# A change to a kernel

A Trainium2 kernel in raw Bass. Each change is traced through the code before it is run; then its result is given, and at the end why.

## The inputs

From the reference program:

~~~python
kernel_name = 'mk_adaln_ffn_d1_seqx_r2_2e9d1d'
~~~

The reference program's inputs, by name, type and shape:

~~~text
x: float32 [8, 512, 2048]
itok_B_0_23: int32 [8]
L0_cond_W: float32 [2048, 2048]
L0_cond_b: float32 [2048]
L0_cond_lora_As: float32 [32, 2048, 16]
L0_cond_lora_Bs: float32 [32, 16, 2048]
L0_ffn_route_w: float32 [8, 2048]
L0_ffn_A: float32 [8, 16, 2048]
L0_ffn_Bw: float32 [8, 2048, 16]
~~~

## The kernel

This version passes the check below. Lines that stand in the diff are not repeated here, as marked.

~~~python
from contextlib import ExitStack
import concourse.bass as bass
from concourse import mybir
ALU = mybir.AluOpType
ACT = mybir.ActivationFunctionType
AX_X = mybir.AxisListType.X
F32 = mybir.dt.float32
F32R = mybir.dt.float32r
I32 = mybir.dt.int32
P = 128
GROUP = 32
NGROUPS = P // GROUP
def adaln_ffn(nc, xT, slot_of, W, PT, bias, loraA, loraB, BwT, outT):
    NB, NQ, _, PC, T = xT.shape
    C = NQ * PC
    NP2 = C // 2
    NWB, NWH, _, WO, WI = W.shape
    E = 8
    R = 16
    ER = E * R
# ... lines 21 to 29 stand in the diff
    SRING = 4
    NWP = NWB * NWH
    PT_PARTS = [(0, 2), (2, 4), (4, 8), (8, 12), (12, 16)]
    NPT = len(PT_PARTS)
    OPEN = NWB // 2
    ORDER = [(blk, part) for part in range(NWH) for blk in range(OPEN)] + [
        (blk, part) for blk in range(OPEN, NWB) for part in range(NWH)]
    DONE = [max(n for n in range(NWP) if ORDER[n][0] == blk) + 1 for blk in range(NWB)]
    NPIECES = NB * NQ
    assert ER == P and WI == 2 * P and NWB == NP2 and NB * R == P and BIAS_ROW < GROUP
    ctx = ExitStack()
    with ctx:
        def sb(name, shape, dt=F32, scope=ctx):
            return scope.enter_context(nc.sbuf_tensor(name, shape, dt))
        def psum(name, shape):
            return ctx.enter_context(nc.psum_tensor(name, shape, F32))
        def sem(name):
            return ctx.enter_context(nc.semaphore(name))
        phase1 = ExitStack()
        w_ring = sb("w_ring", [P, WRING, WO, WI], F32, phase1)
        phase1.close()
        x_hi = sb("x_hi", [P, SRING, 2, T], F32R)
        x_lo = sb("x_lo", [P, SRING, 2, T], F32R)
        assert WRING == 2 * SRING and WO * WI == 2 * T
# ... lines 54 to 78 stand in the diff
        m_lo = sb("m_lo", [P, C, ER], F32R)
        ext = [sb(f"ext{i}", [P, C, GROUP]) for i in range(2)]
# ... lines 81 to 107 stand in the diff
        d_w = [sem(f"d_w{i}") for i in range(WRING)]
# ... lines 109 to 122 stand in the diff
        def x_landed(eng, k):
            eng.wait_ge(d_x[k % XRING], 16 * (k // XRING + 1))
        def x_pair(u, j):
# ... lines 126 to 138 stand in the diff
            if blk == 3:
                return [(bank_r, 6, 1), (bank_l, 7, 1)]
            return [(bank_out[blk % 2], 2 * blk, 2)]
        M_LOTS = [sum(len(w_banks(b)) for b in range(blk + 1)) for blk in range(NWB)]
        def out_banks(u, j):
            nt = UNITS[u][2]
            if nt == T:
                return bank_out[j % 2][:, :, :]
            return bank_out[j // 2 % 2][:, j % 2, :].rearrange("p (i t) -> p i t", i=2)
        def pairs_added(u, j):
            if UNITS[u][2] == T:
                return NP2 * u + j - 1
            if UNITS[u - 1][2] == T and j < 4:
                return NP2 * u - 1 + j // 2
            return NP2 * u + j - 3
        block = ctx.enter_context(nc.Block())
        @block.sync
        def _(sp):
            def load_w(n):
                if n >= WRING:
                    sp.wait_ge(t_w, n - WRING + 1)
                blk, part = ORDER[n]
                if n == 0:
                    sp.dma_start(w_ring[:, 0, 0:WO // 2, :], W[blk, part, :, 0:WO // 2, :]).then_inc(d_w_first, 16)
                    sp.dma_start(w_ring[:, 0, WO // 2:WO, :], W[blk, part, :, WO // 2:WO, :]).then_inc(d_w[0], 16)
                else:
                    sp.dma_start(w_ring[:, n % WRING, :, :], W[blk, part]).then_inc(d_w[n % WRING], 16)
            def load_x(k):
                slot = k % XRING
# ... lines 168 to 174 stand in the diff
                sp.wait_ge(v_out, (k + 1) * (PC // 2))
                sp.dma_start(outT[k // NQ, k % NQ], x_ring[:, k % XRING, :, :]).then_inc(d_out[k % XRING], 16)
            for n in range(NWP):
                load_w(n)
                if n in (1, 3, 5):
                    k = 2 + n // 2
                    c0, c1 = PT_PARTS[k]
                    sp.dma_start(pt[:, c0:c1, :], PT[:, c0:c1, :]).then_inc(d_pt[k], 16)
                if n == 7:
                    sp.dma_start(bias_sb[:, :], bias).then_inc(d_bias, 16)
                if n == BW_AT:
                    sp.dma_start(bw_raw, BwT).then_inc(d_bw, 16)
                if n >= NWP - 4 * NQ and n % 4 == 3:
                    load_x((n - NWP + 4 * NQ) // 4)
            for k in range(NQ, XRING):
                load_x(k)
            LAG = 2
            LAST = NPIECES - NQ
            for k in range(LAST):
                store(k)
                if k >= LAG and k - LAG + XRING < NPIECES:
                    load_x(k - LAG + XRING)
            for u in range(NB - 1, NU):
                b, t0, nt = UNITS[u]
                for j in range(NP2):
                    sp.wait_ge(v_out, NP2 * u + j + 1)
                    q, c = 2 * j // PC, 2 * j % PC
                    sp.dma_start(outT[b, q, :, c:c + 2, t0:t0 + nt], x_pair(u, j)).then_inc(d_last, 16)
            for s in range(XRING):
                sp.wait_ge(d_out[s], 16 * len(range(s, LAST, XRING)))
# ... lines 205 to 230 stand in the diff
                if u == 2:
                    pool.wait_ge(d_la, 16 * (NB - 2))
# ... lines 233 to 254 stand in the diff
                c0, c1 = PT_PARTS[k]
                act.dma_start(pt[:, c0:c1, :], PT[:, c0:c1, :]).then_inc(d_pt[k], 16)
            act.dma_start(slots[:, :], slot_of).then_inc(d_slots, 16)
            act.wait_ge(d_slots, 16)
            slot = [act.value_load(slots[0:1, b:b + 1], min_val=0, max_val=NSLOTS - 1) for b in range(NB)]
            def load_a(b0, b1):
                for b in range(b0, b1):
                    act.dma_start(la[:, b, :, :].rearrange("p c r -> p (c r)"),
                                  loraA[bass.ds(slot[b], 1), :, :].rearrange("s p n -> p (s n)")).then_inc(
                                      d_la0 if b < 2 else d_la, 16)
            def copy(out, in_, done):
                act.activation(out, in_, ACT.Copy).then_inc(done, 1)
            def m_block(n):
                act.wait_ge(t_w, DONE[n])
                for bank, c, k in w_banks(n):
                    sums = bank[:, :, 0:PN] if k == 2 else bank[:, 0:PN].unsqueeze(1)
                    copy(m_hi[:, c:c + k, :], sums[:, :, E:PN], a_m)
# ... lines 272 to 292 stand in the diff
                m_block(n)
            def split_hi(u, j):
                b, _, nt = UNITS[u]
                g = NP2 * u + j
                if u == 0 and j < SRING:
                    act.wait_ge(t_w, NWP - WRING + j + 1)
                elif g >= SRING:
                    act.wait_ge(t_main, g - SRING + 1)
                x_landed(act, NQ * b + 2 * j // PC)
                copy(x_hi[:, g % SRING, :, 0:nt], x_pair(u, j), a_xhi)
            for j in range(SRING):
# ... lines 304 to 336 stand in the diff
                dve.tensor_tensor(out, a, b, ALU.subtract).then_inc(done, 1)
            def m_block(n):
                for i, (bank, c, k) in enumerate(w_banks(n)):
                    sums = bank[:, :, 0:PN] if k == 2 else bank[:, 0:PN].unsqueeze(1)
                    dve.wait_ge(a_m, 3 * (M_LOTS[n] - len(w_banks(n)) + i + 1))
                    sub(m_lo[:, c:c + k, :], sums[:, :, E:PN], m_hi[:, c:c + k, :], v_m)
            dve.memset(warm[:, :], 0.0).then_inc(v_warm, 1)
            dve.wait_ge(d_bias, 16)
            for c in range(C):
                for k in range(NPT):
                    if c == PT_PARTS[k][0]:
                        dve.wait_ge(d_pt[k], 16)
                if c == 0:
                    dve.tensor_scalar(pb_sum[0][:, :], pt[:, 0, :], bias_sb[:, 0:1], None, ALU.mult).then_inc(v_pb, 1)
                else:
                    dve.wait_ge(v_pb, c)
# ... lines 353 to 371 stand in the diff
                m_block(n)
            def split_lo(u, j):
                nt = UNITS[u][2]
                g = NP2 * u + j
                if u == 0 and j < SRING:
                    dve.wait_ge(t_w, NWP - SRING + j + 1)
                elif g >= SRING:
# ... lines 379 to 430 stand in the diff
                dve.tensor_tensor(x, out_banks(u, j), x, ALU.add).then_inc(v_out, 1)
            dve.wait_ge(g_const, CONSTS)
            for j in range(SRING):
# ... lines 434 to 449 stand in the diff
                weigh_lo(u)
                if u >= 1:
                    for j in range(NP2 - HELD[u] + 1, NP2):
                        add_x(u - 1, j)
            for j in range(NP2):
                add_x(NU - 1, j)
        @block.tensor
        def _(pe):
            mm = pe.matmul
            def w_piece(n):
                blk, part = ORDER[n]
                if part == 0 and blk >= OPEN:
                    pe.wait_ge(v_m, M_LOTS[blk - OPEN if blk < OPEN + 2 else blk - 2])
                halves = ((0, WO // 2), (WO // 2, WO)) if n == 0 else ((0, WO),)
                for o0, o1 in halves:
                    if o1 == WO:
                        pe.wait_ge(d_w[n % WRING], 16 * (n // WRING + 1))
                    else:
                        pe.wait_ge(d_w_first, 16)
                    for i in range(2):
                        bank = w_banks(blk)[i][0][:, 0:PN] if len(w_banks(blk)) == 2 else w_banks(blk)[0][0][:, i, 0:PN]
                        for o in range(o0, o1):
                            k = part * WO + o
                            for p in range(NPT):
                                if blk == 0 and i == 0 and k == PT_PARTS[p][0]:
                                    pe.wait_ge(d_pt[p], 16)
                            last = mm(bank, w_ring[:, n % WRING, o, i * P:(i + 1) * P],
                                      pt[:, k, :], start=(k == 0), stop=(k == C - 1))
                last.then_inc(t_w, 1)
            pe.wait_ge(v_warm, 1)
            for _ in range(WARM_UP):
                mm(bank_h[:, :], warm[:, 0:P], warm[:, :], start=True, stop=True)
            for n in range(BP_AT):
                w_piece(n)
            pe.wait_ge(g_lb, 1)
            pe.wait_ge(v_m, M_LOTS[OPEN - 1])
            for c in range(C):
                last = mm(bank_l[:, 0:PN], lb_cols[:, c, :, :].rearrange("p b r -> p (b r)"), pt[:, c, :],
                          start=(c == 0), stop=(c == C - 1))
# ... lines 489 to 505 stand in the diff
                if u == 0 and j < 2:
                    pe.wait_ge(v_m, M_LOTS[-1])
                else:
                    pe.wait_ge(v_out, pairs_added(u, j))
                if u == 0 and j == 0:
                    pe.wait_ge(v_bw, 1)
                if j == 0:
                    pe.wait_ge(v_whlo, u + 1)
                hi, lo = wh_hi[u % 2][:, 0:nt], wh_lo[u % 2][:, 0:nt]
                for i in range(2):
                    o = slice((2 * j + i) * P, (2 * j + i + 1) * P)
                    out = out_banks(u, j)[:, i, :]
                    mm(out, bw_hi[:, o], hi, start=True, stop=False)
# ... lines 519 to 529 stand in the diff
                        if c % PC == 0:
                            x_landed(pe, NQ * b + c // PC)
                        if u == 0 and c % 2 == 0:
                            pe.wait_ge(a_m, 3 * M_LOTS[c // 2])
                        last = mm(bank_e[g * GROUP:(g + 1) * GROUP, 0:nt], ext[u % 2][:, c, :], x_pair(u, c // 2)[:, c % 2, :],
# ... lines 535 to 541 stand in the diff
                for j in range(NP2):
                    g = NP2 * u + j
                    pe.wait_ge(v_xlo, g + 1)
                    for i in range(2):
                        c = 2 * j + i
                        hi, lo = x_hi[:, g % SRING, i, 0:nt], x_lo[:, g % SRING, i, 0:nt]
                        mm(h, m_hi[:, c, :], hi, start=(c == 0), stop=False)
                        mm(h, m_hi[:, c, :], lo, start=False, stop=False)
                        last = mm(h, m_lo[:, c, :], hi, start=False, stop=(c == C - 1))
                    last.then_inc(t_main, 1)
                    if j == LOG_AT:
# ... lines 553 to 569 stand in the diff
            for j in range(NP2):
                out_pair(NU - 1, j)
def kernel(x, itok_B_0_23, L0_cond_W, L0_cond_b, L0_cond_lora_As, L0_cond_lora_Bs, L0_ffn_route_w, L0_ffn_A, L0_ffn_Bw):
    import numpy as np
    import concourse.bacc as bacc
    from concourse.bass_utils import run_bass_kernel_spmd
    x, slot_of, W, bias, loraA, loraB, route_w, A, Bw = (np.asarray(a) for a in (
        x, itok_B_0_23, L0_cond_W, L0_cond_b, L0_cond_lora_As, L0_cond_lora_Bs, L0_ffn_route_w, L0_ffn_A, L0_ffn_Bw))
    nb, t, d = x.shape
    dout, din = W.shape
    nslots, _, r = loraA.shape
    e = route_w.shape[0]
    c, pc, wblock, wo = d // P, 4, 2 * P, 4
    arrays = {
        "xT": x.reshape(nb, t, c // pc, pc, P).transpose(0, 2, 4, 3, 1),
        "slot_of": slot_of.reshape(1, nb),
        "W": W.reshape(dout // (wo * P), wo, P, din // wblock, wblock).transpose(3, 0, 2, 1, 4),
        "PT": np.concatenate([route_w, A.reshape(e * r, dout)]).reshape(e * r + e, dout // P, P).transpose(2, 1, 0),
        "bias": bias.reshape(dout // P, P).T,
        "loraA": loraA.reshape(nslots, c, P, r).transpose(0, 2, 1, 3).reshape(nslots, P, c * r),
        "loraB": loraB.reshape(nslots, r, dout // P, P).transpose(0, 3, 2, 1).reshape(nslots, P, dout // P * r),
        "BwT": Bw.transpose(0, 2, 1).reshape(e * r, dout),
    }
    arrays = {name: np.ascontiguousarray(a) for name, a in arrays.items()}
    nc = bacc.Bacc("TRN2", target_bir_lowering=False, num_devices=1)
    ins = [nc.dram_tensor(name, a.shape, mybir.dt.from_np(a.dtype), kind="ExternalInput").ap() for name, a in arrays.items()]
    outT = nc.dram_tensor("outT", arrays["xT"].shape, F32, kind="ExternalOutput").ap()
    adaln_ffn(nc, *ins, outT)
    got = run_bass_kernel_spmd(nc, [arrays], core_ids=[0]).results[0]["outT"]
    return np.ascontiguousarray(got.transpose(0, 4, 1, 3, 2).reshape(nb, t, d))
~~~

## The check

Each version is built for the chip and then run in the instruction-level simulator with its race detector on. The run must end, and the outputs must be finite and agree with the reference within bounds. A version can fail by a data race, a semaphore race, a deadlock, NaN or inf, wrong values, a read of memory that it has not written, or a refusal by the build. The simulator fills memory that was never written with NaN and refuses most reads of bytes that still belong to an earlier tile.

## Change 1, to the kernel above

~~~diff
--- before.py
+++ after.py
@@ -21,9 +21,7 @@
     PN = ER + E
     SCALING = 32 / R
     NSLOTS = loraA.shape[0]
-    TQ = T // P
     BIAS_ROW = E + R
-    BLK = T // GROUP
     STACK = 3 * GROUP
     XRING = 12
     WRING = 8
@@ -54,25 +52,26 @@
         x_ring = sb("x_ring", [P, XRING, PC, T])
         lb = x_ring[:, 8, :, :].rearrange("p c t -> p (c t)").rearrange("p (b c r) -> p b c r", b=NB, c=C)
         bw_raw = x_ring[:, 9, :, :].rearrange("p c t -> p (c t)")
-        place = x_ring[:, 10, 0:2, :].rearrange("p c t -> p (c t)").rearrange("p (b g j) -> p b g j", b=NB, g=NGROUPS)
         lb_cols = x_ring[:, 11, :, :].rearrange("p c t -> p (c t)").rearrange("p (c b r) -> p c b r", b=NB, c=C)
-        EARLY = range(8, 12)
+        EARLY = (8, 9, 11)
         phase1 = ExitStack()
         pt = sb("pt", [P, C, PN], F32, phase1)
-        g_a = sb("g_a", [P, NB, PN], F32, phase1)
+        g_a = sb("g_a", [GROUP, NB, PN], F32, phase1)
         bp = sb("bp", [P, PN], F32, phase1)
-        gz = sb("gz", [P, PN], F32, phase1)
+        pb = sb("pb", [1, PN], F32, phase1)
         warm = sb("warm", [P, T], mybir.dt.bfloat16, phase1)
-        z_route = sb("z_route", [P, PN], F32, phase1)
-        to_bias_row = sb("to_bias_row", [P, NGROUPS, GROUP], F32, phase1)
-        spread0 = sb("spread0", [P, E, R], F32, phase1)
+        ones = sb("ones", [P, 1], F32, phase1)
+        beats0 = sb("beats0", [P, E, R], F32, phase1)
         phase1.close()
-        e_part = sb("e_part", [GROUP, NGROUPS, T])
-        logt = sb("logt", [GROUP, BLK, GROUP])
+        e_top = sb("e_top", [2 * GROUP, T])
+        e_two = sb("e_two", [2 * GROUP, T])
+        e_odd = sb("e_odd", [GROUP, T])
+        e_sum = sb("e_sum", [GROUP, T])
         wh_hi = [sb(f"wh_hi{i}", [P, T], F32R) for i in range(2)]
         wh_lo = [sb(f"wh_lo{i}", [P, T], F32R) for i in range(2)]
-        h_sb = sb("h_sb", [P, T])
-        assert C * PN + NB * PN + 3 * PN + 2 * P + T // 2 <= 10 * T, "the second lot covers the first"
+        wh = sb("wh", [P, T])
+        w_sb = sb("w_sb", [P, T])
+        assert C * PN + NB * PN + 2 * PN + P + 1 + T // 2 <= 10 * T, "the second lot covers the first"
         pb_sum = [sb(f"pb_sum{i}", [P, PN]) for i in range(2)]
         bias_sb = sb("bias_sb", [P, C])
         m_hi = sb("m_hi", [P, C, ER], F32R)
@@ -81,27 +80,23 @@
         la = sb("la", [P, NB, C, R])
         bw_hi = sb("bw_hi", [P, C * P], F32R)
         bw_lo = sb("bw_lo", [P, C * P], F32R)
-        g_st = sb("g_st", [P, NB, PN], F32R)
-        e_bias = sb("e_bias", [GROUP, 1])
+        g_st = sb("g_st", [STACK, NB, 3, ER], F32R)
+        g_h, g_own, g_rival = g_a[:, :, E:PN], g_a[:, :, 0:E].unsqueeze(3).broadcast_to([GROUP, NB, E, R]), (
+            g_a[:, :, 0:E].unsqueeze(2).broadcast_to([GROUP, NB, R, E]))
+        G_PARTS = ((0, g_h, lambda ap: ap), (1, g_own, lambda ap: ap.rearrange("p b (e r) -> p b e r", e=E)),
+                   (2, g_rival, lambda ap: ap.rearrange("p b (r e) -> p b r e", e=E)))
+        e_bias = sb("e_bias", [2 * GROUP, 1])
         e_st = sb("e_st", [STACK, T], F32R)
         slots = sb("slots", [1, NB], I32)
-        prefer = sb("prefer", [GROUP, E])
-        top = sb("top", [GROUP, BLK])
-        top_split = sb("top_split", [GROUP, BLK, 2], F32R)
-        is_top = sb("is_top", [GROUP, BLK, E])
-        score = sb("score", [GROUP, BLK, E])
-        best = sb("best", [GROUP, BLK])
-        one_hot = sb("one_hot", [GROUP, BLK, E])
-        spread = sb("spread", [P, ER], F32R)
-        w_tok = sb("w_tok", [GROUP, BLK, GROUP])
-        w_rows = sb("w_rows", [GROUP, T])
-        w_er = sb("w_er", [P, T], F32R)
+        beats = sb("beats", [P, ER], F32R)
+        all_beaten = sb("all_beaten", [P, 1])
+        logits = sb("logits", [P, T])
+        ahead = sb("ahead", [P, T], F32R)
         bank_e = psum("bank_e", [P, T])
         bank_h = psum("bank_h", [P, T])
         bank_r = psum("bank_r", [P, T])
         bank_l = psum("bank_l", [P, T])
         bank_out = [psum(f"bank_out{i}", [P, 2, T]) for i in range(2)]
-        g_banks = [(bank_e, 0, 3), (bank_h, 3, 6), (bank_r, 6, NB)]
         d_slots, d_bias, d_bw, d_lb, d_la0, d_la = (sem(n) for n in ("d_slots", "d_bias", "d_bw", "d_lb", "d_la0", "d_la"))
         d_pt = [sem(f"d_pt{i}") for i in range(NPT)]
         d_w_first = sem("d_w_first")
@@ -109,14 +104,15 @@
         d_x = [sem(f"d_x{i}") for i in range(XRING)]
         d_out = [sem(f"d_out{i}") for i in range(XRING)]
         d_last = sem("d_last")
+        d_g = sem("d_g")
         g_zero, g_const, g_lb, g_ext = sem("g_zero"), sem("g_const"), sem("g_lb"), sem("g_ext")
-        g_sum = sem("g_sum")
-        t_pb, t_bp, t_g, t_w = (sem(n) for n in ("t_pb", "t_bp", "t_g", "t_w"))
-        t_ext, t_main, t_log, t_stack, t_route, t_out = (sem(n) for n in ("t_ext", "t_main", "t_log", "t_stack", "t_route", "t_out"))
-        a_spread, a_bp, a_ghi, a_bw, a_m = (sem(n) for n in ("a_spread", "a_bp", "a_ghi", "a_bw", "a_m"))
-        a_xhi, a_e, a_ehi, a_w, a_h, a_wh = (sem(n) for n in ("a_xhi", "a_e", "a_ehi", "a_w", "a_h", "a_wh"))
-        v_warm, v_pb, v_gz, v_g, v_glo, v_elo, v_bw, v_m, v_xlo, v_top, v_route, v_wh, v_whlo, v_out = (
-            sem(n) for n in ("v_warm", "v_pb", "v_gz", "v_g", "v_glo", "v_elo", "v_bw", "v_m", "v_xlo", "v_top", "v_route", "v_wh", "v_whlo", "v_out"))
+        t_pb, t_bp, t_w = (sem(n) for n in ("t_pb", "t_bp", "t_w"))
+        t_ext, t_main, t_log, t_rival, t_stack, t_count, t_out = (
+            sem(n) for n in ("t_ext", "t_main", "t_log", "t_rival", "t_stack", "t_count", "t_out"))
+        a_beats, a_bp, a_ghi, a_bw, a_m = (sem(n) for n in ("a_beats", "a_bp", "a_ghi", "a_bw", "a_m"))
+        a_xhi, a_top, a_odd, a_ehi, a_log, a_wh = (sem(n) for n in ("a_xhi", "a_top", "a_odd", "a_ehi", "a_log", "a_wh"))
+        v_warm, v_pb, v_glo, v_bw, v_m, v_xlo, v_two, v_sum, v_elo, v_ahead, v_w, v_wh, v_whlo, v_out = (
+            sem(n) for n in ("v_warm", "v_pb", "v_glo", "v_bw", "v_m", "v_xlo", "v_two", "v_sum", "v_elo", "v_ahead", "v_w", "v_wh", "v_whlo", "v_out"))
         UNITS = [(b, 0, T) for b in range(NB - 1)] + [(NB - 1, t, T // 2) for t in (0, T // 2)]
         NU = len(UNITS)
         HELD = [2] * (NU - 1) + [3]
@@ -126,13 +122,12 @@
             b, t0, nt = UNITS[u]
             k = NQ * b + 2 * j // PC
             return x_ring[:, k % XRING, 2 * j % PC:2 * j % PC + 2, t0:t0 + nt]
-        CONSTS = E + 1 + 1 + NGROUPS + 1 + 2
         WARM_UP = 6
         BW_AT = 19
-        BP_AT, G_AT = 20, 24
-        EHI_AT, ELO_AT, LOG_AT, W_AT = 5, 1, 4, 3
-        SUMS = 3
-        TOPS = 9
+        BP_AT = 20
+        TWO_AT, ODD_AT, SUM_AT, EHI_AT, ELO_AT = 0, 0, 1, 1, 2
+        LOG_AT, AHEAD_AT, COUNT_AT, W_AT = 4, 5, 6, 7
+        CONSTS = 1 + (2 + E - 1) + 1 + (E - 1) + 1
         def w_banks(blk):
             if blk == 2:
                 return [(bank_e, 4, 1), (bank_h, 5, 1)]
@@ -168,7 +163,7 @@
                 if k >= XRING:
                     sp.wait_ge(d_out[slot], 16 * (k // XRING))
                 elif slot in EARLY:
-                    sp.wait_ge(t_g, len(g_banks))
+                    sp.wait_ge(t_bp, 1)
                     sp.wait_ge(v_bw, 1)
                 sp.dma_start(x_ring[:, slot, :, :], xT[k // NQ, k % NQ]).then_inc(d_x[slot], 16)
             def store(k):
@@ -205,26 +200,28 @@
             sp.wait_ge(d_last, 16 * NP2 * (NU - NB + 1))
         @block.gpsimd
         def _(pool):
-            zeroed = (place, to_bias_row[:, :, :], z_route[:, :], e_bias[:, :], spread0[:, :, :], w_tok[:, :, :], w_er[:, :].bitcast(F32),
-                      ext[0][:, :, :], ext[1][:, :, :])
+            zeroed = (e_bias[:, :], g_a[:, :, :], ext[0][:, :, :], ext[1][:, :, :])
             for t in zeroed:
                 pool.memset(t, 0.0).then_inc(g_zero, 1)
-            for e in range(E):
-                pool.memset(prefer[:, e:e + 1], float(E - e)).then_inc(g_const, 1)
-            pool.wait_ge(g_zero, len(zeroed))
-            pool.memset(to_bias_row[:, :, BIAS_ROW:BIAS_ROW + 1], 1.0).then_inc(g_const, 1)
-            def where_zero(ap, value, base, pattern):
-                pool.affine_select(out=ap, in_=ap, compare_op=ALU.not_equal, fill=value, base=base,
-                                   pattern=pattern, channel_multiplier=1).then_inc(g_const, 1)
-            where_zero(place[:, :, :, E:E + R], SCALING, 0, [[-R, NB], [0, NGROUPS], [-1, R]])
-            where_zero(e_bias[:, :], 1.0, -BIAS_ROW, [[0, 1]])
-            for g in range(NGROUPS):
-                if g:
-                    pool.wait_ge(g_const, E + 3 + g)
-                where_zero(z_route[:, 0:E], 1.0, -GROUP * g, [[-1, E]])
-            where_zero(spread0[:, :, :], 1.0, 0, [[-1, E], [0, R]])
-            pool.wait_ge(g_const, CONSTS - 1)
-            where_zero(spread0[:, :, :], 1.0, -E, [[-1, E], [0, R]])
+            pool.memset(ones[:, :], 1.0).then_inc(g_const, 1)
+            pool.memset(beats0[:, :, :], 1.0).then_inc(g_zero, 1)
+            pool.memset(all_beaten[:, :], -0.5).then_inc(g_zero, 1)
+            pool.wait_ge(g_zero, len(zeroed) + 2)
+            def select(ap, keep, value, base, pattern, channel=1):
+                pool.affine_select(out=ap, in_=ap, compare_op=keep, fill=value, base=base,
+                                   pattern=pattern, channel_multiplier=channel).then_inc(g_const, 1)
+            select(e_bias[:, :], ALU.not_equal, 1.0, -BIAS_ROW, [[0, 1]])
+            select(g_a[:, :, 0:E], ALU.not_equal, 1.0, 0, [[0, NB], [-1, E]])
+            select(beats0[:, :, :], ALU.is_ge, 0.0, 0, [[-R, E], [0, R]])
+            pool.wait_ge(g_const, 4)
+            select(beats0[:, :, :], ALU.is_ge, 0.0, -1, [[R + 1, E], [0, R]], -1)
+            for e in range(1, E):
+                pool.wait_ge(g_const, 4 + e)
+                select(beats0[:, 0:e, :], ALU.not_equal, -1.0, -R * e, [[-1, e], [0, R]])
+            for e in range(1, E):
+                if e >= 2:
+                    pool.wait_ge(g_const, 4 + E + e - 2)
+                select(all_beaten[:, :], ALU.is_ge, e - 0.5, R * e - 1, [[0, 1]], -1)
             pool.wait_ge(d_lb, 16 * NB)
             pool.tensor_copy(lb_cols, lb.rearrange("p b c r -> p c b r")).then_inc(g_lb, 1)
             def load_ext(u):
@@ -233,22 +230,9 @@
                 if u >= 2:
                     pool.wait_ge(t_ext, u - 1)
                 pool.tensor_copy(ext[u % 2][:, :, E:E + R], la[:, UNITS[u][0], :, :]).then_inc(g_ext, 1)
-            def add_groups(u):
-                nt = UNITS[u][2]
-                part = e_part[:, :, 0:nt]
-                pool.wait_ge(a_e, NGROUPS * u + 2)
-                pool.tensor_tensor(part[:, 0, :], part[:, 0, :], part[:, 1, :], ALU.add).then_inc(g_sum, 1)
-                pool.wait_ge(a_e, NGROUPS * u + 4)
-                pool.tensor_tensor(part[:, 2, :], part[:, 2, :], part[:, 3, :], ALU.add).then_inc(g_sum, 1)
-                pool.wait_ge(g_sum, SUMS * u + 2)
-                pool.tensor_tensor(part[:, 0, :], part[:, 0, :], part[:, 2, :], ALU.add).then_inc(g_sum, 1)
             pool.wait_ge(d_la0, 16 * 2)
-            load_ext(0)
-            load_ext(1)
             for u in range(NU):
-                add_groups(u)
-                if u + 2 < NU:
-                    load_ext(u + 2)
+                load_ext(u)
         @block.scalar
         def _(act):
             for k in range(2):
@@ -272,21 +256,29 @@
                     for i in range(2):
                         copy(ext[i][:, c:c + k, 0:E], sums[:, :, 0:E], a_m)
             act.wait_ge(g_const, CONSTS)
-            copy(spread[:, :], spread0[:, :, :].rearrange("p e r -> p (e r)"), a_spread)
+            copy(beats[:, :], beats0[:, :, :].rearrange("p e r -> p (e r)"), a_beats)
             for n in range(NWB):
-                if n == 1:
+                if n == 0:
+                    act.wait_ge(t_w, 2)
                     for b in range(NB):
                         act.dma_start(lb[:, b, :, :].rearrange("p c r -> p (c r)"),
                                       loraB[bass.ds(slot[b], 1), :, :].rearrange("s p n -> p (s n)")).then_inc(d_lb, 16)
                     load_a(0, 2)
                 if n == BP_AT // NWH:
                     act.wait_ge(t_bp, 1)
-                    copy(bp[:, :], bank_l[:, 0:PN], a_bp)
-                if n == G_AT // NWH:
+                    act.activation(bp[:, :], bank_l[:, 0:PN], ACT.Copy, scale=float(SCALING)).then_inc(a_bp, 1)
+                    act.wait_ge(t_pb, 1)
+                    copy(pb[:, :], bank_r[0:1, 0:PN], a_bp)
+                    act.wait_ge(a_bp, 2)
+                    for b in range(NB):
+                        act.dma_start(g_a[E:E + R, b, :], bp[b * R:(b + 1) * R, :]).then_inc(d_g, 16)
+                    act.dma_start(g_a[BIAS_ROW:BIAS_ROW + 1, :, :], pb[:, :].unsqueeze(1).broadcast_to([1, NB, PN])).then_inc(d_g, 16)
                     load_a(2, NB)
                 if n == NWB - 1:
-                    act.wait_ge(v_g, len(g_banks))
-                    copy(g_st[:, :, :], g_a[:, :, :], a_ghi)
+                    act.wait_ge(d_g, 16 * (NB + 1))
+                    for k, part, form in G_PARTS:
+                        for i in range(2):
+                            copy(form(g_st[i * GROUP:(i + 1) * GROUP, :, k, :]), part, a_ghi)
                 if n == NWB - 2:
                     act.wait_ge(d_bw, 16)
                     copy(bw_hi[:, :], bw_raw, a_bw)
@@ -304,33 +296,35 @@
                 split_hi(0, j)
             for u, (b, _, nt) in enumerate(UNITS):
                 act.wait_ge(t_ext, u + 1)
-                act.activation(e_part[:, 0, 0:nt], bank_e[0:GROUP, 0:nt], ACT.Identity, bias=e_bias[:, 0:1]).then_inc(a_e, 1)
-                for g in range(1, NGROUPS):
-                    copy(e_part[:, g, 0:nt], bank_e[g * GROUP:(g + 1) * GROUP, 0:nt], a_e)
-                for j in range(SRING, NP2):
-                    split_hi(u, j)
+                if u >= 1:
+                    act.wait_ge(v_two, u)
+                act.activation(e_top[:, 0:nt], bank_e[2 * GROUP:4 * GROUP, 0:nt], ACT.Identity,
+                               bias=e_bias[:, 0:1]).then_inc(a_top, 1)
+                for j in range(NP2):
+                    if j == ODD_AT:
+                        act.wait_ge(v_two, u + 1)
+                        if u >= 1:
+                            act.wait_ge(v_sum, u)
+                        copy(e_odd[:, 0:nt], e_two[GROUP:2 * GROUP, 0:nt], a_odd)
+                    if j < SRING:
+                        split_hi(u, SRING + j)
+                    elif u + 1 < NU:
+                        split_hi(u + 1, j - SRING)
                     if j == EHI_AT:
-                        act.wait_ge(g_sum, SUMS * (u + 1))
+                        act.wait_ge(v_sum, u + 1)
                         if u >= 1:
                             act.wait_ge(t_stack, u)
-                        copy(e_st[0:GROUP, 0:nt], e_part[:, 0, 0:nt], a_ehi)
-                        copy(e_st[2 * GROUP:3 * GROUP, 0:nt], e_part[:, 0, 0:nt], a_ehi)
-                for j in range(SRING):
-                    if j == W_AT:
-                        act.wait_ge(v_route, u + 1)
+                        copy(e_st[0:GROUP, 0:nt], e_sum[:, 0:nt], a_ehi)
+                        copy(e_st[2 * GROUP:3 * GROUP, 0:nt], e_sum[:, 0:nt], a_ehi)
+                    if j == LOG_AT:
+                        act.wait_ge(t_log, u + 1)
                         if u >= 1:
-                            act.wait_ge(t_route, u)
-                        copy(w_er[0:GROUP, 0:nt], w_rows[:, 0:nt], a_w)
-                    if u + 1 < NU:
-                        split_hi(u + 1, j)
-                act.wait_ge(t_main, NP2 * (u + 1))
-                if u >= 1:
-                    act.wait_ge(v_whlo, u)
-                copy(h_sb[:, 0:nt], bank_h[:, 0:nt], a_h)
+                            act.wait_ge(v_w, u)
+                        copy(logits[:, 0:nt], bank_l[:, 0:nt], a_log)
                 act.wait_ge(v_wh, u + 1)
                 if u >= 2:
                     act.wait_ge(t_out, NP2 * (u - 1))
-                copy(wh_hi[u % 2][:, 0:nt], h_sb[:, 0:nt], a_wh)
+                copy(wh_hi[u % 2][:, 0:nt], wh[:, 0:nt], a_wh)
         @block.vector
         def _(dve):
             def sub(out, a, b, done):
@@ -353,19 +347,10 @@
                     dve.scalar_tensor_tensor(out=pb_sum[c % 2][:, :], in0=pt[:, c, :], scalar=bias_sb[:, c:c + 1],
                                              in1=pb_sum[(c - 1) % 2][:, :], op0=ALU.mult, op1=ALU.add).then_inc(v_pb, 1)
             for n in range(NWB):
-                if n == G_AT // NWH:
-                    dve.wait_ge(t_pb, 1)
-                    dve.tensor_tensor(gz[:, :], bank_r[:, 0:PN], z_route[:, :], ALU.add).then_inc(v_gz, 1)
-                    dve.wait_ge(v_gz, 1)
-                    for i, (bank, b0, b1) in enumerate(g_banks):
-                        dve.wait_ge(t_g, i + 1)
-                        sums = bank[:, 0:(b1 - b0) * PN].rearrange("p (b n) -> p b n", n=PN)
-                        dve.tensor_tensor(g_a[:, b0:b1, :], sums, gz[:, :].unsqueeze(1).broadcast_to([P, b1 - b0, PN]),
-                                          ALU.add).then_inc(v_g, 1)
                 if n == NWB - 1:
-                    dve.wait_ge(a_ghi, 1)
-                    low = slice(2 * GROUP, 3 * GROUP)
-                    sub(g_st[low, :, :], g_a[low, :, :], g_st[low, :, :], v_glo)
+                    for k, part, form in G_PARTS:
+                        dve.wait_ge(a_ghi, 2 * k + 1)
+                        sub(form(g_st[2 * GROUP:3 * GROUP, :, k, :]), part, form(g_st[0:GROUP, :, k, :]), v_glo)
                 if n == NWB - 2:
                     dve.wait_ge(a_bw, 1)
                     sub(bw_lo[:, :], bw_raw, bw_hi[:, :], v_bw)
@@ -379,52 +364,47 @@
                     dve.wait_ge(t_main, g - SRING + 1)
                 dve.wait_ge(a_xhi, g + 1)
                 sub(x_lo[:, g % SRING, :, 0:nt], x_pair(u, j), x_hi[:, g % SRING, :, 0:nt], v_xlo)
+            def sum_two(u):
+                nt = UNITS[u][2]
+                dve.wait_ge(a_top, u + 1)
+                if u >= 1:
+                    dve.wait_ge(a_odd, u)
+                dve.tensor_tensor(e_two[:, 0:nt], bank_e[0:2 * GROUP, 0:nt], e_top[:, 0:nt], ALU.add).then_inc(v_two, 1)
+            def sum_all(u):
+                nt = UNITS[u][2]
+                dve.wait_ge(a_odd, u + 1)
+                if u >= 1:
+                    dve.wait_ge(a_ehi, 2 * u)
+                dve.tensor_tensor(e_sum[:, 0:nt], e_two[0:GROUP, 0:nt], e_odd[:, 0:nt], ALU.add).then_inc(v_sum, 1)
             def split_e(u):
                 nt = UNITS[u][2]
                 dve.wait_ge(a_ehi, 2 * u + 1)
                 if u >= 1:
                     dve.wait_ge(t_stack, u)
-                sub(e_st[GROUP:2 * GROUP, 0:nt], e_part[:, 0, 0:nt], e_st[0:GROUP, 0:nt], v_elo)
-            def choose(u):
-                nt = UNITS[u][2]
-                k = nt // GROUP
-                over_e = lambda ap: ap.unsqueeze(2).broadcast_to([GROUP, k, E])
-                seen = logt[:, 0:k, 0:E]
-                hi, lo = top_split[:, 0:k, 0], top_split[:, 0:k, 1]
-                dve.wait_ge(t_log, u + 1)
-                n = TOPS * u
-                dve.transpose(logt[:, 0:k, :].rearrange("p k c -> p (k c)"), bank_l[0:GROUP, 0:nt]).then_inc(v_top, 1)
-                dve.wait_ge(v_top, n + 1)
-                dve.tensor_reduce(top[:, 0:k], seen, AX_X, ALU.max).then_inc(v_top, 1)
-                dve.wait_ge(v_top, n + 2)
-                dve.tensor_tensor(is_top[:, 0:k, :], seen, over_e(top[:, 0:k]), ALU.is_ge).then_inc(v_top, 1)
-                dve.tensor_copy(hi, top[:, 0:k]).then_inc(v_top, 1)
-                dve.wait_ge(v_top, n + 3)
-                dve.tensor_tensor(score[:, 0:k, :], is_top[:, 0:k, :], prefer[:, :].unsqueeze(1).broadcast_to([GROUP, k, E]),
-                                  ALU.mult).then_inc(v_top, 1)
-                dve.wait_ge(v_top, n + 4)
-                dve.tensor_tensor(lo, top[:, 0:k], hi, ALU.subtract).then_inc(v_top, 1)
-                dve.wait_ge(v_top, n + 5)
-                dve.tensor_reduce(best[:, 0:k], score[:, 0:k, :], AX_X, ALU.max).then_inc(v_top, 1)
-                dve.wait_ge(v_top, n + 7)
-                dve.tensor_tensor(one_hot[:, 0:k, :], score[:, 0:k, :], over_e(best[:, 0:k]), ALU.is_equal).then_inc(v_top, 1)
-                dve.wait_ge(v_top, n + 8)
-                dve.tensor_tensor(w_tok[:, 0:k, 0:2 * E].rearrange("p k (i e) -> p k i e", e=E),
-                                  one_hot[:, 0:k, :].unsqueeze(2).broadcast_to([GROUP, k, 2, E]),
-                                  top_split[:, 0:k, :].unsqueeze(3).broadcast_to([GROUP, k, 2, E]), ALU.mult).then_inc(v_top, 1)
-                dve.wait_ge(v_top, n + 9)
-                if u >= 1:
-                    dve.wait_ge(a_w, u)
-                dve.transpose(w_rows[:, 0:nt], w_tok[:, 0:k, :].rearrange("p k c -> p (k c)")).then_inc(v_route, 1)
+                sub(e_st[GROUP:2 * GROUP, 0:nt], e_sum[:, 0:nt], e_st[0:GROUP, 0:nt], v_elo)
+            def compare(u):
+                nt = UNITS[u][2]
+                dve.wait_ge(a_log, u + 1)
+                dve.wait_ge(t_rival, u + 1)
+                if u >= 1:
+                    dve.wait_ge(t_count, u)
+                dve.tensor_tensor(ahead[:, 0:nt], logits[:, 0:nt], bank_r[:, 0:nt], ALU.is_gt).then_inc(v_ahead, 1)
+            def weight(u):
+                nt = UNITS[u][2]
+                dve.wait_ge(t_count, u + 1)
+                dve.scalar_tensor_tensor(out=w_sb[:, 0:nt], in0=bank_r[:, 0:nt], scalar=all_beaten[:, 0:1], in1=logits[:, 0:nt],
+                                         op0=ALU.is_ge, op1=ALU.mult).then_inc(v_w, 1)
             def weigh(u):
                 nt = UNITS[u][2]
-                dve.wait_ge(a_h, u + 1)
-                dve.wait_ge(t_route, u + 1)
-                dve.tensor_tensor(h_sb[:, 0:nt], h_sb[:, 0:nt], bank_r[:, 0:nt], ALU.mult).then_inc(v_wh, 1)
+                dve.wait_ge(t_main, NP2 * (u + 1))
+                dve.wait_ge(v_w, u + 1)
+                if u >= 1:
+                    dve.wait_ge(a_wh, u)
+                dve.tensor_tensor(wh[:, 0:nt], bank_h[:, 0:nt], w_sb[:, 0:nt], ALU.mult).then_inc(v_wh, 1)
             def weigh_lo(u):
                 nt = UNITS[u][2]
                 dve.wait_ge(a_wh, u + 1)
-                sub(wh_lo[u % 2][:, 0:nt], h_sb[:, 0:nt], wh_hi[u % 2][:, 0:nt], v_whlo)
+                sub(wh_lo[u % 2][:, 0:nt], wh[:, 0:nt], wh_hi[u % 2][:, 0:nt], v_whlo)
             def add_x(u, j):
                 x = x_pair(u, j)
                 dve.wait_ge(t_out, NP2 * u + j + 1)
@@ -434,16 +414,22 @@
                 split_lo(0, j)
             for u in range(NU):
                 for j in range(NP2):
+                    if j == TWO_AT:
+                        sum_two(u)
+                    if j == SUM_AT:
+                        sum_all(u)
+                    if j == ELO_AT:
+                        split_e(u)
+                    if j == AHEAD_AT:
+                        compare(u)
+                    if j == W_AT:
+                        weight(u)
                     if j < SRING:
                         split_lo(u, SRING + j)
                     elif u + 1 < NU:
                         split_lo(u + 1, j - SRING)
                     if u >= 1 and 1 <= j <= NP2 - HELD[u]:
                         add_x(u - 1, j - 1)
-                    if j == ELO_AT:
-                        split_e(u)
-                    if j == LOG_AT:
-                        choose(u)
                 weigh(u)
                 if u >= 1:
                     add_x(u - 1, NP2 - HELD[u])
@@ -489,17 +475,8 @@
             last.then_inc(t_bp, 1)
             pe.wait_ge(v_pb, C)
             pe.wait_ge(g_const, CONSTS)
-            mm(bank_r[:, 0:PN], to_bias_row[:, :, :].rearrange("p g j -> p (g j)"), pb_sum[(C - 1) % 2][:, :],
-               start=True, stop=True).then_inc(t_pb, 1)
-            for n in range(BP_AT, G_AT):
-                w_piece(n)
-            pe.wait_ge(a_bp, 1)
-            pe.wait_ge(v_gz, 1)
-            for bank, b0, b1 in g_banks:
-                for b in range(b0, b1):
-                    last = mm(bank[:, (b - b0) * PN:(b - b0 + 1) * PN], place[:, b, :, :], bp[:, :], start=True, stop=True)
-                last.then_inc(t_g, 1)
-            for n in range(G_AT, NWP):
+            mm(bank_r[0:1, 0:PN], ones[:, :], pb_sum[(C - 1) % 2][:, :], start=True, stop=True).then_inc(t_pb, 1)
+            for n in range(BP_AT, NWP):
                 w_piece(n)
             def out_pair(u, j):
                 nt = UNITS[u][2]
@@ -519,11 +496,14 @@
                     mm(out, bw_hi[:, o], lo, start=False, stop=False)
                     last = mm(out, bw_lo[:, o], hi, start=False, stop=True)
                 last.then_inc(t_out, 1)
-            pe.wait_ge(v_glo, 1)
+            pe.wait_ge(v_glo, 3)
+            pe.wait_ge(a_ghi, 6)
+            pe.wait_ge(a_beats, 1)
             for u, (b, _, nt) in enumerate(UNITS):
                 pe.wait_ge(g_ext, u + 1)
                 if u >= 1:
-                    pe.wait_ge(a_e, NGROUPS * u)
+                    pe.wait_ge(a_top, u)
+                    pe.wait_ge(v_two, u)
                 for r in range(C // NGROUPS):
                     for g in range(NGROUPS):
                         c = r * NGROUPS + g
@@ -535,7 +515,7 @@
                                   start=(r == 0), stop=(r == C // NGROUPS - 1))
                 last.then_inc(t_ext, 1)
                 if u >= 1:
-                    pe.wait_ge(a_h, u)
+                    pe.wait_ge(v_wh, u)
                 else:
                     pe.wait_ge(v_m, M_LOTS[-1])
                 h = bank_h[:, 0:nt]
@@ -553,17 +533,17 @@
                         pe.wait_ge(a_ehi, 2 * (u + 1))
                         pe.wait_ge(v_elo, u + 1)
                         if u >= 1:
-                            pe.wait_ge(v_top, TOPS * (u - 1) + 1)
-                        mm(bank_l[:, 0:nt], g_st[0:STACK, b, 0:P], e_st[:, 0:nt], start=True, stop=True).then_inc(t_log, 1)
-                        mm(h, g_st[0:STACK, b, E:PN], e_st[:, 0:nt], start=False, stop=False).then_inc(t_stack, 1)
+                            pe.wait_ge(a_log, u)
+                            pe.wait_ge(v_w, u)
+                        e_all = e_st[:, 0:nt]
+                        mm(bank_l[:, 0:nt], g_st[:, b, 1, :], e_all, start=True, stop=True).then_inc(t_log, 1)
+                        mm(bank_r[:, 0:nt], g_st[:, b, 2, :], e_all, start=True, stop=True).then_inc(t_rival, 1)
+                        mm(h, g_st[:, b, 0, :], e_all, start=False, stop=False).then_inc(t_stack, 1)
                     if u >= 1 and 1 <= j <= NP2 - HELD[u]:
                         out_pair(u - 1, j - 1)
-                pe.wait_ge(a_w, u + 1)
-                if u >= 1:
-                    pe.wait_ge(v_wh, u)
-                else:
-                    pe.wait_ge(a_spread, 1)
-                mm(bank_r[:, 0:nt], spread[:, :], w_er[:, 0:nt], start=True, stop=True).then_inc(t_route, 1)
+                    if j == COUNT_AT:
+                        pe.wait_ge(v_ahead, u + 1)
+                        mm(bank_r[:, 0:nt], beats[:, :], ahead[:, 0:nt], start=True, stop=True).then_inc(t_count, 1)
                 if u >= 1:
                     for j in range(NP2 - HELD[u], NP2):
                         out_pair(u - 1, j)
~~~

### Trace

**1. Hunks in order.**
- Buffers: `place`, `gz`, `z_route`, `to_bias_row`, `spread0`, `e_part`, `logt` and the routing tiles go. `e_top`, `e_two`, `e_odd`, `e_sum`, `wh`, `w_sb`, `beats0`, `beats`, `ones`, `pb`, `all_beaten`, `logits`, `ahead` come. `g_a` is 32 rows; `g_st` is `[STACK, NB, 3, ER]`; `EARLY = (8, 9, 11)`.
- Semaphores: `d_g`, `a_top`, `a_odd`, `a_log`, `v_two`, `v_sum`, `v_ahead`, `v_w`, `t_rival`, `t_count` come; `CONSTS` changes.
- Sync: EARLY slots wait `t_bp`.
- Pool: constants rebuilt with `select`; `add_groups` goes.
- ACT: `bp` scaled, `pb`, DMAs into `g_a`, `g_st` copies, the `e_*` chain, `logits`.
- DVE: `g_st` low part, `sum_two`, `sum_all`, `compare`, `weight`, `weigh`.
- PE: `t_pb` into `bank_r[0:1]`, one `w_piece` loop, log, rival, stack and count matmuls.

**2. Overlay and EARLY.** The second lot after `phase1.close()` holds `e_top`, `e_two`, `e_odd`, `e_sum`, two `wh_hi`, two `wh_lo`, `wh`, `w_sb`: 10T columns, as the assert says. Could `e_top` overwrite `g_a` or `pt` early? Its first write waits `t_ext`, which follows PE's `v_glo` 3, `a_ghi` 6 and `a_beats` 1; those close the reads of `g_a` and `beats0`. Slot 10 no longer holds `place`, so leaving it out of EARLY is sound. Slot 11 is last read by the matmuls ending in `t_bp`, which itself follows `g_lb`, the read of slot 8.

**3. Pool's first constants.** Four memsets plus `beats0` and `all_beaten` raise `g_zero` to 6; `pool.wait_ge(g_zero, len(zeroed) + 2)` waits for 6. `g_const` then counts: `ones` 1, `e_bias` 2, `g_a` 3, first `beats0` select 4. `wait_ge(g_const, 4)` covers the in-place re-read; the second `beats0` select makes 5. Loop with `wait_ge(g_const, 4 + e)`: e=1 waits 5 and makes 6; e=4 waits 8 and makes 9; e=7 waits 11 and makes 12. Each select waits for exactly its predecessor.

**4. Pool's `all_beaten` loop.** The count is 12 on entry. e=1 has no wait and makes 13; its source is the memset, covered by `g_zero`. e=2 runs `pool.wait_ge(g_const, 4 + E + e - 2)` = 4+8+0 = 12. Is 12 enough? The value 12 is reached by the last `beats0` select, before e=1 of this loop has finished. The e=2 select reads and writes `all_beaten[:, :]` in place, the bytes that e=1 writes. e=3 waits 13, which is e=1's increment, while its input comes from e=2 (14). e=7 waits 17, while e=6 makes 18. Every one of the six waits is one short. Total after e=7: 12+7 = 19; `CONSTS` = 1+9+1+7+1 = 19, so the total is right and only the inner waits lag.

Does anything else order the pair? Between e=1 and e=2 there is only that wait on the same queue. The Trainium skill's GPSIMD page says completion gates only what waits on the instruction's semaphore and does not hold back the next Pool instruction. Its measured stale read concerns partitions of another core; here the partitions match, so on silicon the same core would likely see its own write, though the page does not say so. For the check, however, ordering is by a wait or an explicit drain: the kernel itself puts a completion wait between dependent Pool instructions elsewhere, as in the `4 + e` loop and in the removed `g_sum` chain. The read-after-write and write-after-write of `all_beaten` have none. Finding: an unordered pair on one [128,1] tile.

**5. `g_a` chain on ACT.** `act.wait_ge(g_const, CONSTS)` precedes, so the identity rows are in `g_a`. `a_bp` reaches 2 before the DMAs read `bp` and `pb`. The DMAs write rows 8..23 and row 24, disjoint rows, and raise `d_g` by 16 each for NB+1 transfers; the only wait is for the full `16 * (NB + 1)`, so no partial count is used. `g_st` copies raise `a_ghi` to 6; DVE waits `2 * k + 1`, the copy to rows 0:32 that it reads. Its two SBUF inputs start at partition 0, the same quadrant, and its output starts at 64.

**6. Expert-bank chain.** For u=0: ACT reads `bank_e[64:128]` after `t_ext` 1; `sum_two` waits `a_top` 1 before reading rows 0:64 of the bank, so the two engines are apart. ACT copies `e_odd` after `v_two` 1, `sum_all` waits `a_odd` 1, ACT splits after `v_sum` 1, `split_e` waits `a_ehi` 1. For u=1, PE's next write of `bank_e` waits `a_top` 1 and `v_two` 1. The last unit, half wide, uses the same counts.

**7. Log, rival, count.** PE at j=4 issues log, rival and stack after `a_ehi` and `v_elo`. Can ACT at j=4 block it? `split_hi(u + 1, 0)` needs `t_main` 8u+5, raised by PE at j=4 before the log. DVE at j=5 waits `a_log` and `t_rival`; PE at j=6 waits `v_ahead`; DVE at j=7 waits `t_count`. PE's j=6 and j=7 inputs `v_xlo` come from DVE's j=2 and j=3. No cycle appears. `bank_r` is rewritten by count only after `v_ahead`, and by the next rival only after `v_w`; `bank_l` only after `a_log`.

**8. Weight and weigh.** `weight` has one PSUM tensor, one SBUF tensor and a pointer scalar `all_beaten`, which is legal; `dve.wait_ge(g_const, CONSTS)` stands before it. `weigh` reads `bank_h` after all eight `t_main` of the unit, and PE restarts `bank_h` after `v_wh`. `wh` is rewritten after `a_wh`, and `weigh_lo`'s read is done earlier through `v_whlo`, `t_out` and `add_x`.

**9. Weighing.** Steps 2, 3 and 5 to 8 close by their waits; no illegal operand or cycle was found. Step 4 does not close: `wait_ge(g_const, 12)` admits the second `all_beaten` select while the first may be unfinished, and the same repeats to e=7. It occurs in the opening constants, before the main loop. The values would likely be right if Pool ran strictly in turn, so the forecast is a report from the race detector, with the remaining doubt being whether it orders same-engine Pool accesses by itself.

Verdict before the run: it fails with a data race (chance of passing: 8 in 100).

### Result

The version was refused by the build.

~~~text
AssertionError: ran out of SBUF while allocating tensor logits (dt.float32[128, 512]); need 2048B, have 156B (base=229188, top=229344)
  line 577, in kernel: adaln_ffn(nc, *ins, outT)
  line 93, in adaln_ffn: logits = sb("logits", [P, T])
  line 41, in sb: return scope.enter_context(nc.sbuf_tensor(name, shape, dt))
~~~

## Trying a fix

The message says `logits` needs 2048 B with 156 B left; `ahead` needs another 2048 B. Together they lack roughly 4096 - 156 = 3940 B. The change widened `g_st` and added `wh`, `w_sb`, `logits` and `ahead`. Three of these hold one value after another: `logits` becomes `w_sb` in `weight`, and that becomes `wh` in `weigh`. Working in place frees 4096 B; moving `pb_sum` and `bias_sb` into phase 1 would free only 1152 B. The second lot becomes 8T = 4096 columns, still above the first lot's 3921. The next `logits` copy must wait `v_whlo`, which also follows `a_wh`. Step 4's `all_beaten` waits stay one short and are mended too.

~~~diff
--- before.py
+++ after.py
@@ -70,7 +70,5 @@
         wh_hi = [sb(f"wh_hi{i}", [P, T], F32R) for i in range(2)]
         wh_lo = [sb(f"wh_lo{i}", [P, T], F32R) for i in range(2)]
-        wh = sb("wh", [P, T])
-        w_sb = sb("w_sb", [P, T])
-        assert C * PN + NB * PN + 2 * PN + P + 1 + T // 2 <= 10 * T, "the second lot covers the first"
+        assert C * PN + NB * PN + 2 * PN + P + 1 + T // 2 <= 8 * T, "the second lot covers the first"
         pb_sum = [sb(f"pb_sum{i}", [P, PN]) for i in range(2)]
         bias_sb = sb("bias_sb", [P, C])
@@ -221,5 +219,5 @@
             for e in range(1, E):
                 if e >= 2:
-                    pool.wait_ge(g_const, 4 + E + e - 2)
+                    pool.wait_ge(g_const, 4 + E + e - 1)
                 select(all_beaten[:, :], ALU.is_ge, e - 0.5, R * e - 1, [[0, 1]], -1)
             pool.wait_ge(d_lb, 16 * NB)
@@ -320,10 +318,10 @@
                         act.wait_ge(t_log, u + 1)
                         if u >= 1:
-                            act.wait_ge(v_w, u)
+                            act.wait_ge(v_whlo, u)
                         copy(logits[:, 0:nt], bank_l[:, 0:nt], a_log)
                 act.wait_ge(v_wh, u + 1)
                 if u >= 2:
                     act.wait_ge(t_out, NP2 * (u - 1))
-                copy(wh_hi[u % 2][:, 0:nt], wh[:, 0:nt], a_wh)
+                copy(wh_hi[u % 2][:, 0:nt], logits[:, 0:nt], a_wh)
         @block.vector
         def _(dve):
@@ -393,5 +391,5 @@
                 nt = UNITS[u][2]
                 dve.wait_ge(t_count, u + 1)
-                dve.scalar_tensor_tensor(out=w_sb[:, 0:nt], in0=bank_r[:, 0:nt], scalar=all_beaten[:, 0:1], in1=logits[:, 0:nt],
+                dve.scalar_tensor_tensor(out=logits[:, 0:nt], in0=bank_r[:, 0:nt], scalar=all_beaten[:, 0:1], in1=logits[:, 0:nt],
                                          op0=ALU.is_ge, op1=ALU.mult).then_inc(v_w, 1)
             def weigh(u):
@@ -401,9 +399,9 @@
                 if u >= 1:
                     dve.wait_ge(a_wh, u)
-                dve.tensor_tensor(wh[:, 0:nt], bank_h[:, 0:nt], w_sb[:, 0:nt], ALU.mult).then_inc(v_wh, 1)
+                dve.tensor_tensor(logits[:, 0:nt], bank_h[:, 0:nt], logits[:, 0:nt], ALU.mult).then_inc(v_wh, 1)
             def weigh_lo(u):
                 nt = UNITS[u][2]
                 dve.wait_ge(a_wh, u + 1)
-                sub(wh_lo[u % 2][:, 0:nt], wh[:, 0:nt], wh_hi[u % 2][:, 0:nt], v_whlo)
+                sub(wh_lo[u % 2][:, 0:nt], logits[:, 0:nt], wh_hi[u % 2][:, 0:nt], v_whlo)
             def add_x(u, j):
                 x = x_pair(u, j)
~~~

The 4096 B freed cover the roughly 3940 B missing, so both tensors fit. `v_whlo` orders both earlier readers before the next logits copy, and it is raised before the next unit's waits, so no cycle arises. `compare` is closed by `t_count` before `weight` overwrites. The `all_beaten` waits become 13 to 18, under the total of 19. The remaining risk is a fault of the larger rewrite that the refused build never reached. Chance of passing: 80 in 100.

The patched version passed the check.

The run confirms that the build now fits and that the working in place of `logits` orders its uses; the patched version was not run on a chip. It cures the fault. `wait_ge(v_whlo, u)` gives up no overlap: the next logits copy already waits `t_log`, which follows the next unit's `v_elo`, and DVE raises that after the last `weigh` and `weigh_lo`. The wait on `a_wh` in `weigh` was redundant before the patch too, since the previous `weigh_lo` waits for the same count. The changed `all_beaten` wait was not tested alone, so its need is not proven.

## Why change 1 failed

Every SBUF tensor costs its bytes per partition, whatever its rows, so fewer rows in `g_st` save nothing: it grows from 4352 to 12288 bytes. The new `beats`, `all_beaten`, `logits` and `ahead` add 4612, and the removed tiles from `prefer` to `w_er` return 8480. The net is +4068. Before the change only 128 bytes were free, and that margin kept the build within its limit.

On a chip. The build refuses this version, so no program exists and nothing reaches a chip.

The trace in hindsight. No step added up SBUF. Step 1 noted `g_st` as `[STACK, NB, 3, ER]` without its bytes, and step 2 took "10T columns, as the assert says", which only shows that the second lot covers the first. That everything fits was assumed.

The shapes are printed: T = 512 from `WO * WI == 2 * T`, C = 16, NB = 8. The tensors up to `all_beaten` come to 212648 bytes, and `logits` and `ahead` make 216744. The Trainium skill's SBUF page leaves about 208 KiB, so the sum of the printed tensors alone is about 3,800 over.

Step 4's count is right: `4 + E + e - 2` gives 12 at e=2, while e=1's increment makes 13. The patched version waits `4 + E + e - 1`. Whether the checker would have reported the shorter wait is not shown by any run; the build stops earlier, so it could not come first.

To carry over. When a change adds or resizes SBUF tensors, sum the bytes per partition of all tensors allocated at the same time, counting memory that two lots share once at the larger lot, against the usable size. An assert that one lot covers another says nothing of the whole.
